# A change to a kernel

A Trainium2 kernel in raw Bass. Each change is traced through the code before it is run; then its result is given, and at the end why.

## The inputs

From the reference program:

~~~python
kernel_name = 'mk_sandwich_d2_jaxref_r8_917bb6'
~~~

The reference program's inputs, by name, type and shape:

~~~text
L0_attn_x: float32 [2, 1024, 256]
L0_attn_wq_codes: float32 [256, 2048]
L0_attn_wq_scales: float32 [8, 2048]
L0_attn_bq: float32 [2048]
L0_attn_wk_codes: float32 [256, 2048]
L0_attn_wk_scales: float32 [8, 2048]
L0_attn_bk: float32 [2048]
L0_attn_wv_codes: float32 [256, 2048]
L0_attn_wv_scales: float32 [8, 2048]
L0_attn_bv: float32 [2048]
L0_attn_wo_codes: float32 [2048, 256]
L0_attn_wo_scales: float32 [64, 256]
L0_attn_bo: float32 [256]
L0_ffn_gate_w: float32 [704, 256]
L0_ffn_up_w: float32 [704, 256]
L0_ffn_down_w: float32 [256, 704]
L0_ffn_gate_s: float32 [704]
L0_ffn_up_s: float32 [704]
L0_ffn_down_s: float32 [256]
L1_attn_w_attn: float32 [256, 768]
L1_attn_b_attn: float32 [768]
L1_attn_w_proj: float32 [256, 256]
L1_attn_b_proj: float32 [256]
L1_ffn_gate_w: float32 [16, 256]
L1_ffn_Wg: float32 [16, 256, 128]
L1_ffn_Wu: float32 [16, 256, 128]
L1_ffn_Wd: float32 [16, 128, 256]
L1_ffn_sWg: float32 [256, 256]
L1_ffn_sWu: float32 [256, 256]
L1_ffn_sWd: float32 [256, 256]
~~~

## The kernel

This version passes the check below. Parts that the changes do not touch are left out, as marked.

~~~python
import itertools
from contextlib import ExitStack
import concourse.bass as bass
from concourse import mybir
F32 = mybir.dt.float32
F32R = mybir.dt.float32r
F16 = mybir.dt.float16
BF16 = mybir.dt.bfloat16
ALU = mybir.AluOpType
ACT = mybir.ActivationFunctionType
AX = mybir.AxisListType
P = 128
BATCH, SEQ, C = 2, 1024, 256
TOK = BATCH * SEQ
TT = TOK // P
KC = C // P
NB = 512
GT = NB // P
# ... lines 19 to 30 left out
    def __init__(self, sem, base=0):
        self.sem, self.base, self.n = sem, base, 0
# ... lines 33 to 42 left out
class Stage:
# ... lines 44 to 47 left out
    def halves(self, n, shape):
        return [self.sb(f"{n}_{h}", shape, F32R) for h in ("hi", "lo")]
    def sem(self, n):
        return self.ctx.enter_context(self.nc.semaphore(f"{self.name}_{n}"))
# ... lines 52 to 57 left out
    for kt in range(KC):
# ... lines 59 to 87 left out
class Norm:
    groups = TT // GT
    EARLIER, LATER = slice(0, GT // 2), slice(GT // 2, GT)
    sizes = dict(stats=TT * 6, mean_var=TT * 2, power=GT, veps=TT, neg_mean=TT, rstd=TT, offset=TT)
    def __init__(self, nc, ctx, k, name, *, x=None, load=False, out=None, bank=0, room, ahead=0):
        self.nc, self.k, self.x, self.load, self.out, self.bank = nc, k, x, load or x is None, out, bank
        self.ahead, self.meanwhile = ahead, nothing
        self.done = dict(gpsimd=ahead, scalar=ahead, vector=ahead)
        self.scalings = 0
        self.lag = 0 if x is None else 2
        st = Stage(nc, ctx, name)
        small, at = {}, 0
        for n, size in self.sizes.items():
            small[n] = room[:, at:at + size]
            at += size
        self.stats = small["stats"].rearrange("p (t n) -> p t n", t=TT)
        self.mean_var = small["mean_var"].rearrange("p (t n) -> p t n", t=TT)
        self.power, self.veps, self.neg_mean, self.rstd = (small[n] for n in ("power", "veps", "neg_mean", "rstd"))
        self.offset = small["offset"]
        self.loaded = [st.sem(f"loaded{g}") for g in range(self.groups if x is None else 2 * int(load))]
        self.own, self.pool_own = (st.sem(n) for n in ("own", "pool_own"))
        if x is not None:
            self.acc_stats, self.acc_ready, self.acc_normed = (st.sem(n) for n in ("acc_stats", "acc_ready", "acc_normed"))
        if out is None:
            self.x_stats, self.x_ready, self.x_normed = (st.sem(n) for n in ("x_stats", "x_ready", "x_normed"))
            self.turned, self.hi_done, self.lo_done = (st.sem(n) for n in ("turned", "hi_done", "lo_done"))
        else:
            self.stored = st.sem("stored")
        if x is not None:
            self.x_final = st.sem("x_final")
        self.link = Count(self.own)
    def tiles(self, g):
        return range(g * GT, (g + 1) * GT)
    def part(self, a, g):
        return a[:, g * GT:(g + 1) * GT, :]
# ... lines 123 to 128 stand in the diff
                self.load_x(sp, g)
        if self.out is not None:
            rows = self.out.rearrange("(g t p) c -> g p t c", t=GT, p=P)
            for g in range(self.groups - 1):
                sp.wait_ge(self.x_final, g + 1)
                sp.dma_start(rows[g], self.part(self.x, g)).then_inc(self.stored, 16)
            for n, tiles in enumerate((self.LATER, self.EARLIER)):
                sp.wait_ge(self.x_final, self.groups + n)
                sp.dma_start(rows[self.groups - 1][:, tiles, :], self.part(self.x, self.groups - 1)[:, tiles, :]).then_inc(self.stored, 16)
# ... lines 138 to 140 left out
    def scale_and_offset(self, pool, g, stats, ready):
        n = self.scalings
        self.scalings += 1
        cols = slice(g * GT, (g + 1) * GT)
        pool.wait_ge(stats, g + 1)
        mean, var = (self.mean_var[:, cols, which] for which in range(2))
# ... lines 147 to 152 left out
    def early_gpsimd(self, pool, g):
        if self.x is not None:
# ... lines 155 to 157 left out
    def scale_x(self, pool, g):
        if self.out is None:
            self.scale_and_offset(pool, g, self.x_stats, self.x_ready)
# ... lines 161 to 163 left out
    def gpsimd(self, pool):
        if not self.done["gpsimd"]:
            self.prepare(pool)
        for g in range(self.done["gpsimd"], self.groups):
# ... lines 168 to 170 left out
    def statistics(self, dve, src, g, ready, parts=range(3)):
        nc, link = self.nc, self.link
        tiles = list(self.tiles(g))
        for part in parts:
            if part < 2:
                for t in tiles[part * GT // 2:(part + 1) * GT // 2]:
                    link.inc(nc.vector.bn_stats(self.stats[:, t, :], src[:, t, :]))
            else:
                link.wait(dve)
                for t in tiles:
                    ins = nc.vector.bn_aggr(self.mean_var[:, t, :], self.stats[:, t, :])
                ins.then_inc(ready, 1)
    def normalise(self, src, g, done, of=slice(0, GT)):
        for t in self.tiles(g)[of]:
            ins = self.nc.scalar.activation(self.k.acc[:, t, :], src[:, t, :], ACT.Identity, bias=self.offset[:, t:t + 1],
                                            scale=self.rstd[:, t:t + 1])
        ins.then_inc(done, 1)
    def add(self, dve, g):
        if self.x is None:
            dve.wait_ge(self.loaded[g], 16)
        elif self.load and g == self.groups - 1:
            dve.wait_ge(self.loaded[1], 16)
        elif self.load:
            dve.wait_ge(self.loaded[0], 16 * max(self.ahead, g + 1))
        if self.x is not None:
            dve.wait_ge(self.acc_normed, g + 1)
            x = self.part(self.x, g)
            self.nc.vector.tensor_tensor(x, x, self.part(self.k.acc, g), ALU.add).then_inc(self.x_final, 1)
    def piece(self, dve, what, g, part):
        if what == "acc":
            self.statistics(dve, self.k.acc, g, self.acc_stats, (part,))
        elif what == "x":
            dve.wait_ge(self.x_final, g + 1)
            self.statistics(dve, self.x, g, self.x_stats, (part,))
        else:
            dve.wait_ge(self.acc_normed, g + 1)
            tiles = slice(part * GT // 2, (part + 1) * GT // 2)
            x = self.part(self.x, g)[:, tiles, :]
            ins = self.nc.vector.tensor_tensor(x, x, self.part(self.k.acc, g)[:, tiles, :], ALU.add)
            if part:
                ins.then_inc(self.x_final, 1)
    def stats_x(self, dve, g):
        if self.out is None:
            if self.x is not None:
                dve.wait_ge(self.x_final, g + 1)
            self.statistics(dve, self.k.acc if self.x is None else self.x, g, self.x_stats)
    def add_up(self, dve, g):
        self.add(dve, g)
        self.stats_x(dve, g)
    def stats_acc(self, dve, g):
        self.statistics(dve, self.k.acc, g, self.acc_stats)
    def scale_acc(self, pool, g):
        self.scale_and_offset(pool, g, self.acc_stats, self.acc_ready)
    def normalise_acc(self, act, g):
        act.wait_ge(self.acc_ready, g + 1)
        self.normalise(self.k.acc, g, self.acc_normed)
    def early_vector(self, dve, g):
        if self.x is not None:
            self.stats_acc(dve, g)
        if g >= self.ahead + self.lag:
            self.add_up(dve, g - self.lag)
    def early_scalar(self, act, g):
        if self.x is not None:
# ... lines 234 to 236 left out
    def add_gpsimd(self, pool, g):
        pool.wait_ge(self.acc_normed, g + 1)
        x = self.part(self.x, g)
        self.nc.gpsimd.tensor_tensor(x, x, self.part(self.k.acc, g), ALU.add).then_inc(self.x_final, 1)
# ... lines 241 to 244 left out
    def finish_vector(self, dve):
# ... lines 246 to 257 left out
        nc.vector.tensor_tensor(x, x, self.part(self.k.acc, g)[:, self.EARLIER, :], ALU.add).then_inc(self.x_final, 1)
# ... lines 259 to 270 left out
    def banks(self, g):
        return self.k.psum[:, self.bank + g % 2 * KC:self.bank + (g % 2 + 1) * KC, :]
    def columns(self, half, g, kts):
        return self.k.xT[half][:, kts, g * NB:(g + 1) * NB]
    def turn(self, pe, g, banks, kts=range(KC)):
        pe.wait_ge(self.x_normed, g + 1)
        for n, kt in enumerate(kts):
            for j, t in enumerate(self.tiles(g)):
                ins = self.nc.tensor.transpose(banks[:, n, j * P:(j + 1) * P],
                                               self.k.acc[:, t, kt * P:(kt + 1) * P], self.k.ident[:])
        return ins
    def take_hi(self, act, g, banks, kts=range(KC)):
        self.nc.scalar.activation(self.columns(0, g, slice(kts[0], kts[-1] + 1)), banks, ACT.Copy).then_inc(self.hi_done, len(kts))
    def take_turned(self, act, g):
        act.wait_ge(self.turned, g + 1)
        self.take_hi(act, g, self.banks(g))
    def take_lo(self, dve, g, banks, kts=range(KC)):
        dve.wait_ge(self.hi_done, g * KC + kts[-1] + 1)
        cols = slice(kts[0], kts[-1] + 1)
        self.nc.vector.tensor_tensor(self.columns(1, g, cols), banks, self.columns(0, g, cols).bitcast(F32),
                                     ALU.subtract).then_inc(self.lo_done, len(kts))
    def tensor(self, pe):
        if self.out is None:
            for g in range(self.groups):
# ... lines 295 to 298 left out
                self.turn(pe, g, self.banks(g)).then_inc(self.turned, 1)
# ... lines 300 to 327 left out
HP = 2
WO = HP * C
ST = SEQ // P
QG = ST // GT
BATCH_GROUPS = TT // GT // BATCH
def attention0_stage(nc, k, name, ins, after, mlp):
    scale = float(D0) ** -0.5
    passes = H0 // HP
    nq = KC * HP * D0
# ... lines 337 to 348 left out
    SCALE_Q, MULTIPLY = 10, {12: 0, 13: 1, 18: 2, 28: 3}
# ... lines 350 to 389 left out
        for part in range(2):
# ... lines 391 to 393 left out
    def uses_of(m, slot):
        found = []
        for kind, unit, per_pass in (("qk", qk_unit(slot), QK), ("out", out_unit(m, slot), OUTS), ("v", v_unit(m, slot), V)):
            if unit is not None and there(m, unit, per_pass):
# ... lines 398 to 416 left out
        at = ring_place(m, kind, unit) - 2
# ... lines 418 to 421 left out
    with ExitStack() as ctx:
        st = Stage(nc, ctx, name)
        staged = k.x[:].rearrange("p t c -> p (t c)")
        qk_codes_in, qk_scales_in, v_in, wo_in = (staged[:, n * 2 * nq:(n + 1) * 2 * nq] for n in range(4))
        codes = [qk_codes_in[:, 0:nq], qk_codes_in[:, nq:], v_in[:, 0:nq], wo_in[:, 0:nq]]
        scales = [qk_scales_in[:, 0:nq], qk_scales_in[:, nq:], v_in[:, nq:], wo_in[:, nq:]]
# ... lines 428 to 440 left out
        norm = Norm(nc, ctx, k, "norm0", room=v_whole[:, ST - 2:, :].rearrange("p t d -> p (t d)"))
# ... lines 442 to 449 left out
        def sem(n):
            own_sems.append(nc.alloc_semaphore(f"{name}_{n}"))
            return own_sems[-1]
# ... lines 453 to 457 left out
            sem(n) for n in ("multiplied", "w_hi_done", "wo_hi_done", "scale_set", "split"))
        qk_full, qk_hi_done, qk_done = (sem(n) for n in ("qk_full", "qk_hi_done", "qk_done"))
        v_full, v_taken, v_hi_done, v_done = (sem(n) for n in ("v_full", "v_taken", "v_hi_done", "v_done"))
        score_full, max_ready, exp_done, turned = (sem(n) for n in ("score_full", "max_ready", "exp_done", "turned"))
        stored = [sem(f"stored{n}") for n in range(STORES)]
        fetched = [sem(f"fetched{n}") for n in range(2)]
# ... lines 464 to 469 stand in the diff
        flipped, flip_taken, flip_lo_done = sem("flipped"), sem("flip_taken"), sem("flip_lo_done")
        block = ctx.enter_context(nc.Block())
        scores = lambda tile: k.psum[:, tile % 2 * 2:tile % 2 * 2 + 2, :]
        o_bank = lambda group: k.psum[:, 4 + group % 2, :]
        by_query = lambda a: a.rearrange("p (a t n) -> p t a n", a=NSQ, n=SQ)
        in_runs = lambda a: a.rearrange("p (t a n) -> p t a n", a=NSQ, n=SQ)
# ... lines 476 to 482 left out
        def probT_part(part, kt):
            group, j = part // GT, part % GT
            hi, lo = probT_hi[:, j, kt % 2, :, :, :], probT_lo[:, group % 2, :, :, kt, :]
            return [hi.rearrange("p a t n -> p (a t n)"), lo.rearrange("p a t n -> p (a t) n")]
        def part_pair(part):
            group, j = part // GT, part % GT
            lo = probT_lo[:, group % 2, :, :, 2 * j:2 * j + 2, :].rearrange("p a t k n -> p (a t) k n")
            return probT_hi[:, j, :, :, :, :].rearrange("p k a t n -> p (a t) k n"), lo
        in_tiles = lambda a: a.rearrange("p (at n) -> p at n", n=SQ)
        flip_home = v_whole[:].rearrange("p t d -> p (t d)").rearrange("p (k a t n) -> p k a t n", k=ST, a=NSQ, t=len(FLIPPED))
        def tile_of_pair(part, t):
            group, j = part // GT, part % GT
            lo = probT_lo[:, group % 2, :, t, 2 * j:2 * j + 2, :]
            return probT_hi[:, j, :, :, t, :].rearrange("p k a n -> p a k n"), lo
        def split_lo(engine, part, done):
            hi, lo = part_pair(part)
            engine.tensor_tensor(lo, f32(lo), f32(hi), ALU.subtract).then_inc(done, 1)
# ... lines 500 to 516 left out
        def v_piece(piece):
            head, p = piece // 2 % 2, piece % 2
            return slice(p * GT, (p + 1) * GT), head_cols(head)
        @block.sync
        def _(sp):
            def weights_of(m, cols):
                return ins["w_qkvo"][bass.ds(m, 1)].squeeze(0)[:, cols]
            def load_weights(m, first_col, some, done):
                cols = slice(first_col, first_col + some)
                sp.dma_start(staged[:, cols], weights_of(m, cols)).then_inc(done, 16)
            def load_bias(m, done):
                sp.dma_start(bias_all[:], ins["b_qkv"][bass.ds(m, 1)].squeeze(0)).then_inc(done, 16)
            def set_acc(t):
                sp.dma_start(k.acc[:, t, :], ins["bo"].partition_broadcast(P)).then_inc(acc_set, 16)
            def next_weights(m, what):
                if what == "qk codes":
# ... lines 533 to 536 left out
                    load_weights(m + 1, 0, 2 * nq, landed_qk)
                elif what == "qk scales":
                    load_weights(m + 1, 2 * nq, 2 * nq, landed_qk)
# ... lines 540 to 542 left out
                elif what == "v":
                    load_weights(m + 1, 4 * nq, 2 * nq, landed_v)
                else:
                    wait(sp, wo_ready, m, 2, 2)
                    load_weights(m + 1, 6 * nq, 2 * nq, landed_o)
            def next_stage(what):
                if what == "x 0":
                    sp.wait_ge(wqk_ready, 2 * (passes - 1))
                    after.load_x(sp, 0)
                elif what == "x 1":
                    after.load_x(sp, 1)
# ... lines 554 to 556 left out
                else:
                    sp.wait_ge(wo_ready, 2 * passes)
                    mlp.load_first(sp)
            def store(m, tile):
# ... lines 561 to 563 left out
                sp.wait_ge(turned, group * GT + (tile % GT + 1))
# ... lines 565 to 572 left out
            def between(m, tile):
                if first(m) and tile in SET_ACC:
                    sp.wait_ge(norm.turned, norm.groups)
# ... lines 576 to 581 left out
            def exchange(m):
                for group in range(GROUPS):
                    tiles = range(group * GT, (group + 1) * GT)
                    for t in tiles[:3]:
# ... lines 586 to 588 left out
                    for t in tiles[:2]:
                        fetch(m, t)
                    if not flips(m, tiles[3]):
                        store(m, tiles[3])
                    between(m, tiles[3])
                    for t in tiles[2:]:
                        if not flips(m, t):
                            fetch(m, t)
            def load_rest():
# ... lines 598 to 605 stand in the diff
            load_weights(0, nq, nq, landed_first)
            load_weights(0, 3 * nq, nq, landed_first)
            load_bias(0, landed_first)
            for g in range(QG, norm.groups):
                norm.load_x(sp, g)
            load_weights(0, 4 * nq, 2 * nq, landed)
            load_weights(0, 6 * nq, 2 * nq, landed)
            sp.wait_ge(norm.turned, QG)
# ... lines 614 to 621 left out
        flat = lambda t: t[:].rearrange("p a b c -> p (a b c)")
        qk_codes = qk_codes_in.rearrange("p (x k n) -> p x k n", x=2, k=KC)
        head_cols = lambda head: slice(head * D0, (head + 1) * D0)
# ... lines 625 to 627 left out
        def _(pool):
# ... lines 629 to 632 left out
            def first_weights():
# ... lines 634 to 638 left out
                norm.scale_x(pool, QG)
                pool.wait_ge(landed, 2 * 16)
                values = slice(2 * nq, 3 * nq)
                nc.gpsimd.tensor_tensor(codes[2], codes[2], scales[2], ALU.mult).then_inc(split, 1)
                pool.wait_ge(split, 1)
                nc.gpsimd.tensor_tensor(flat(w[0])[:, values], codes[2], one[:].broadcast_to([P, nq]), ALU.mult).then_inc(split, 1)
                pool.wait_ge(split, 2)
                nc.gpsimd.tensor_tensor(flat(w[1])[:, values], codes[2], f32(flat(w[0])[:, values]), ALU.subtract).then_inc(wv_ready, 1)
                for g in range(QG + 1, norm.groups):
# ... lines 648 to 656 left out
            def weights(m, at):
                if not last(m):
                    if at == SCALE_Q:
                        wait(pool, landed_qk, m, 3 * 16, 3 * 16)
                        nc.gpsimd.tensor_tensor(scales[0], scales[0], scale_row[:].broadcast_to([P, nq]),
                                                ALU.mult).then_inc(split, 1)
                    if at in MULTIPLY:
                        which = MULTIPLY[at]
                        if which == 0:
                            wait(pool, split, m, 1, 5)
                        elif which > 1:
                            wait(pool, (landed_v, landed_o)[which - 2], m, 16, 16)
                        nc.gpsimd.tensor_tensor(codes[which], codes[which], scales[which], ALU.mult).then_inc(multiplied, 1)
                    if at in QK_LO:
# ... lines 671 to 673 left out
                        hi, lo = (by_row(h[:, 0:2, :, head_cols(head)]) for h in w)
                        nc.gpsimd.tensor_tensor(lo, by_row(qk_codes[:, :, :, head_cols(head)]), f32(hi), ALU.subtract)
# ... lines 676 to 678 left out
                    if at == V_LO:
                        wait(pool, w_hi_done, m, 3, 2)
                        wait(pool, v_taken, m, V, V)
                        values = slice(2 * nq, 3 * nq)
                        nc.gpsimd.tensor_tensor(flat(w[1])[:, values], codes[2], f32(flat(w[0])[:, values]), ALU.subtract)
# ... lines 684 to 694 left out
            def slot(m, at):
                part = at + 1 - WEIGH_AT
                if first(m) and part == 0:
                    pool.wait_ge(early_hi, 1)
                    hi, lo = probT_part(part, 0)
                    nc.gpsimd.tensor_tensor(lo, f32(lo), f32(in_tiles(hi)), ALU.subtract).then_inc(early_lo, 1)
                    pool.wait_ge(hi_done, 1)
                    hi, lo = probT_part(part, 1)
                    nc.gpsimd.tensor_tensor(lo, f32(lo), f32(in_tiles(hi)), ALU.subtract).then_inc(lo_done, 1)
                elif there(m, part, PARTS):
                    wait(pool, hi_done, m, PARTS, part + 1)
                    if with_flips(m, part):
                        for t in range(GT - len(FLIPPED)):
                            hi, lo = tile_of_pair(part, t)
                            ins = nc.gpsimd.tensor_tensor(lo, f32(lo), f32(hi), ALU.subtract)
# ... lines 710 to 713 left out
                if piece is not None and there(m, piece, V_PIECES):
# ... lines 715 to 731 left out
        def _(pe):
# ... lines 733 to 740 left out
            def project_qk(m, unit):
                b, head, which, c = qk_part(m, unit)
                cols = head_cols(head)
                tokens = slice(b * SEQ + c * NB, b * SEQ + (c + 1) * NB)
# ... lines 745 to 749 left out
                project(nc, ring_bank(m, "qk", unit), lambda kt: [h[:, which, kt, cols] for h in w],
# ... lines 751 to 815 left out
            def slot(m, at):
                if there(m, at + 1, TILES):
                    score(m, at + 1)
                if first(m) and at in TURN_AT:
                    g = TURN_AT[at]
                    if g > QG:
                        pe.wait_ge(norm.lo_done, g * KC)
                    norm.turn(pe, g, turn_banks(g)).then_inc(norm.turned, 1)
# ... lines 824 to 828 left out
                    flip(tile)
                if last(m) and at in TURN_X:
                    g = TURN_X[at]
                    pe.wait_ge(flip_lo_done, GT)
                    after.turn(pe, g, last_turn_banks(g)).then_inc(after.turned, 1)
                if last(m) and at in FIRST_PRODUCTS:
                    mlp.first_product(pe, FIRST_PRODUCTS[at], after.lo_done, first_lo_done)
# ... lines 836 to 847 stand in the diff
            project_qk(0, 2)
            project_qk(0, 3)
            each_slot(pe, slot)
        @block.scalar
        def _(act):
            def take_qk(m, unit):
                b, head, which, c = qk_part(m, unit)
                wait(act, qk_full, m, QK, unit + 1)
                to = (q, key)[which][0][:, head, c * NB:(c + 1) * NB]
                nc.scalar.activation(to, ring_bank(m, "qk", unit), ACT.Identity,
                                     bias=bias_qk[:, which * HP + head:which * HP + head + 1]).then_inc(qk_hi_done, 1)
            def exp(m, tile):
                wait(act, max_ready, m, TILES, tile + 1)
                wait(act, turned, m, TILES, tile - 1)
# ... lines 862 to 869 left out
            def probT_take(m, part):
# ... lines 871 to 875 left out
                if with_flips(m, part):
                    for t in range(GT - len(FLIPPED)):
                        hi, lo = tile_of_pair(part, t)
                        nc.scalar.activation(hi, f32(lo), ACT.Copy)
# ... lines 880 to 884 left out
                if first(m) and part == 0:
                    hi, lo = probT_part(part, 0)
                    nc.scalar.activation(in_tiles(hi), f32(lo), ACT.Copy).then_inc(early_hi, 1)
                    hi, lo = probT_part(part, 1)
                    nc.scalar.activation(in_tiles(hi), f32(lo), ACT.Copy).then_inc(hi_done, 1)
                    return
                hi, lo = part_pair(part)
                nc.scalar.activation(hi, f32(lo), ACT.Copy).then_inc(hi_done, 1)
# ... lines 893 to 902 left out
            def weights(m, at):
                if not last(m):
# ... lines 905 to 910 left out
                    if at == V_HI:
                        wait(act, multiplied, m, 4, 3)
                        wait(act, v_full, m, V, V)
                        nc.scalar.activation(flat(w[0])[:, 2 * nq:3 * nq], codes[2], ACT.Copy).then_inc(w_hi_done, 1)
# ... lines 915 to 919 left out
            def slot(m, at):
# ... lines 921 to 925 left out
                if first(m) and at in TAKE_AT:
                    g = TAKE_AT[at]
                    act.wait_ge(norm.turned, g + 1)
                    norm.take_hi(act, g, turn_banks(g))
                unit = qk_unit(at)
                if unit is not None and there(m, unit, QK):
# ... lines 932 to 934 left out
                if first(m) and at == 0:
                    norm.normalise_x(act, QG + 1)
                piece = v_split_at(m, at)
                if piece is not None and there(m, piece, V_PIECES):
# ... lines 939 to 941 left out
                if last(m):
# ... lines 943 to 945 left out
                        after.normalise_x(act, NORM_X[at])
                    if at == min(FIRST_HI):
                        nc.scalar.activation(neg_max[:, 0:1], neg_max[:, 0:1], ACT.Silu)
                    if at in FIRST_HI:
                        mlp.first_hi(act, FIRST_HI[at], first_scaled, first_hi)
                    if at in TAKE_X:
                        g = TAKE_X[at]
# ... lines 953 to 963 stand in the diff
            each_slot(act, slot)
        @block.vector
        def _(dve):
            steps = norm.link
            def first_weights(which):
                at = slice(which * nq, (which + 1) * nq)
                hi, lo = (flat(h)[:, at] for h in w)
                dve.wait_ge(landed_first if which else consts, 3 * 16)
# ... lines 972 to 977 stand in the diff
                wait(dve, qk_hi_done, m, QK, unit + 1)
                hi, lo = (h[:, head, c * NB:(c + 1) * NB] for h in (q, key)[which])
                nc.vector.scalar_tensor_tensor(
                    out=lo, in0=ring_bank(m, "qk", unit),
                    scalar=bias_qk[:, which * HP + head:which * HP + head + 1],
                    in1=f32(hi), op0=ALU.add, op1=ALU.subtract).then_inc(qk_done, 1)
# ... lines 984 to 995 left out
            def turn_prob(m, tile):
                wait(dve, exp_done, m, TILES, tile + 1)
                wait(dve, stored[(tile - 2) % STORES], m, 16 * TILES // STORES, 16 * ((tile - 2) // STORES + 1))
                nc.vector.transpose(turned_prob[:, tile % 2, :], prob[:, tile % 2, :]).then_inc(turned, 1)
# ... lines 1000 to 1006 left out
            def flip_lo(part):
                dve.wait_ge(hi_done, (passes - 1) * PARTS + part + 1)
                j = part % GT
                for tile in FLIPPED:
                    hi, lo = tile_of_pair(part, tile % GT)
                    whole = scores(tile)[:, j // 2, j % 2 * 2 * P:(j % 2 + 1) * 2 * P].rearrange("p (k a n) -> p a k n", k=2, a=NSQ)
                    ins = nc.vector.tensor_tensor(lo, whole, f32(hi), ALU.subtract)
# ... lines 1014 to 1017 left out
            def invert(m, group):
                cols = slice(group % GT * GT, (group % GT + 1) * GT)
                nc.vector.reciprocal(over_total[:, cols], total[:, cols]).then_inc(inverted, 1)
            def add_up(m, unit):
                group, part = unit // 2, unit % 2
                b, c = group // GT % BATCH, group % QG
                if part == 0:
                    wait(dve, inverted, m, GROUPS, group + 1)
                wait(dve, out_full, m, OUTS, unit + 1)
                bank = ring_bank(m, "out", unit)
                for j in range(2):
                    t = part * 2 + j
                    to, at = k.acc[:, b * ST + c * GT + t, :], group % GT * GT + t
                    so_far = k.acc[:, (b + 1) * ST - 1, :] if first(m) and group in (0, 1, GT) else to
                    add = nc.vector.scalar_tensor_tensor(out=to, in0=bank[:, j * C:(j + 1) * C], scalar=over_total[:, at:at + 1],
                                                         in1=so_far, op0=ALU.mult, op1=ALU.add)
                add.then_inc(added, 1)
            def slot(m, at):
# ... lines 1036 to 1045 left out
                if first(m) and at in TAKE_AT:
                    norm.take_lo(dve, TAKE_AT[at], turn_banks(TAKE_AT[at]))
# ... lines 1048 to 1051 left out
                for kind, unit in uses_of(m, at):
                    (take_qk_lo if kind == "qk" else take_v if kind == "v" else add_up)(m, unit)
                for tile in TAKE_FLIP.get(at, ()) if last(m) else ():
                    take_flip(tile)
                if last(m):
                    if at in STATS_ACC:
                        g = STATS_ACC[at]
                        dve.wait_ge(added, (passes - 1) * OUTS + (6 if g == 0 else 8))
                        after.stats_acc(dve, g)
                    if at in ADD_X:
                        after.add(dve, ADD_X[at])
                    if at in STATS_X:
                        after.stats_x(dve, STATS_X[at])
                    if at == SCALE_MLP:
# ... lines 1066 to 1079 stand in the diff
            each_slot(dve, slot)
            mlp.scale_third(dve)
    nc.clear_and_free_semaphores(own_sems)
    nc.all_engine_barrier()
def f32(ap):
    return ap.bitcast(F32)
class Mlp0:
    def __init__(self, nc, ctx, k, w_dram, scales_dram, out_scale):
        st = Stage(nc, ctx, "mlp0_in")
# ... lines 1089 to 1096 left out
        self.w_first = [self.lending.enter_context(nc.sbuf_tensor(f"mlp0_w_first_{h}", [P, 3, KC, HP * D0], F32R, side="right"))
                        for h in ("hi", "lo")]
# ... lines 1099 to 1101 left out
    def load_first(self, sp):
        sp.dma_start(self.first_part, self.w_dram[0]).then_inc(self.landed[0], 16)
        sp.dma_start(self.first_row, self.out_scale.partition_broadcast(P)).then_inc(self.landed[0], 16)
        sp.dma_start(self.scales[:], self.scales_dram.rearrange("s p n -> p s n")).then_inc(self.landed[0], 16)
# ... lines 1106 to 1116 left out
    def scale_first(self, dve, done):
        dve.wait_ge(self.landed[0], 48)
        dve.wait_ge(self.landed[1], 16)
        for part in (self.first_part, self.second_part):
            self.scale_down(part, self.first_row).then_inc(done, 1)
    def first_hi(self, act, e, scaled, done):
        act.wait_ge(scaled, e + 1)
        self.nc.scalar.activation(self.first_halves[0][:, e, :], (self.first_part, self.second_part)[e], ACT.Copy).then_inc(done, 1)
    def first_lo(self, pool, hi_done, done):
        for e, part in enumerate((self.first_part, self.second_part)):
            pool.wait_ge(hi_done, e + 1)
            self.nc.gpsimd.tensor_tensor(self.first_halves[1][:, e, :], part, f32(self.first_halves[0][:, e, :]),
                                         ALU.subtract).then_inc(done, 1)
    def first_product(self, pe, which, x_done, w_done):
        if which == 0:
            pe.wait_ge(x_done, KC)
            pe.wait_ge(w_done, 1)
        first_col = which * self.cols_up
        project(self.nc, self.k.psum[:, which, :],
# ... lines 1136 to 1140 left out
    def block(self, before, after, early):
# ... lines 1142 to 1149 left out
        sides = (slice(0, P // 2), slice(P // 2, P))
# ... lines 1151 to 1166 left out
        with self.lending, ExitStack() as ctx:
# ... lines 1168 to 1183 left out
            last_sums = lambda bank: k.acc[:, TT - GT + bank * GT // 2:TT - GT + (bank + 1) * GT // 2, :].rearrange("p t n -> p (t n)")
# ... lines 1185 to 1201 left out
            def _(pe):
                def turn(norm, kind, g):
                    wait_slot(pe, (kind, g))
                    norm.turn(pe, g, slot((kind, g))).then_inc(norm.turned, 1)
                def gate_up(s):
# ... lines 1207 to 1214 left out
                    banks = slot(("step", s))
                    gates = lambda kt: weights(slice(kt * IM, (kt + 1) * IM))
                    ups = lambda kt: weights(slice(cols_up + kt * IM, cols_up + (kt + 1) * IM))
                    if narrow(s):
                        for half, (cols_of, full) in enumerate(((gates, gate_full), (ups, up_full))):
                            at = slice(c * NB + half * HALF_NB, c * NB + (half + 1) * HALF_NB)
                            project(nc, banks[:, half, 0:HALF_NB], cols_of, lambda kt: [h[:, kt, at] for h in k.xT]).then_inc(full, 1)
                        return
                    project(nc, banks[:, 0, :], gates, x).then_inc(gate_full, 1)
                    project(nc, banks[:, 1, :], ups, x).then_inc(up_full, 1)
# ... lines 1225 to 1272 left out
            def _(act):
# ... lines 1274 to 1302 left out
                def take_hi(norm, kind, g):
                    act.wait_ge(norm.turned, g + 1)
                    norm.take_hi(act, g, slot((kind, g)))
# ... lines 1306 to 1414 left out
class Moe:
# ... lines 1416 to 1418 left out
        st = Stage(nc, ctx, "moe")
        self.nc, self.k, self.w_dram, self.router_dram, self.norm, self.final = nc, k, w_dram, router_dram, norm, final
# ... lines 1421 to 1487 left out
        waits = {at.start // P: count for count, at in self.parts_of(p)}
# ... lines 1489 to 1516 left out
    def turn(self, pe, g):
        self.norm.turn(pe, g, self.k.psum[:, self.aux[0]:self.aux[1] + 1, :]).then_inc(self.norm.turned, 1)
# ... lines 1519 to 1550 left out
        for count, at in self.parts_of(p):
# ... lines 1552 to 1559 left out
    def logits_of(self, b, bank):
        tiles = self.tiles(b)
        return self.k.psum[:, bank, tiles.start * N_EXPERT:tiles.stop * N_EXPERT]
    def sigmoid_of(self, dve, b, bank):
# ... lines 1564 to 1566 left out
        self.nc.vector.reciprocal(self.score[:, self.tiles(b), :].rearrange("p t e -> p (t e)"), scores).then_inc(self.score_ready, 1)
    def sigmoid(self, act, b, bank):
        tiles = slice(b * TT // BATCH, (b + 1) * TT // BATCH)
# ... lines 1570 to 1573 left out
    def scalar(self, act, p):
# ... lines 1575 to 1583 left out
        if p in self.TAKE_HI:
            act.wait_ge(self.norm.turned, self.TAKE_HI[p] - BATCH_GROUPS + 1)
# ... lines 1586 to 1592 left out
    def split_lo(self, pool, v, part):
        cols = self.part_cols[part]
        pool.wait_ge(self.w_hi_done[part], v + 1)
        hi, lo = (self.half_of(half, v, cols) for half in range(2))
        self.nc.gpsimd.tensor_tensor(lo, self.staged[v % self.STAGED][:, cols], f32(hi), ALU.subtract).then_inc(self.w_ready[part], 1)
# ... lines 1598 to 1600 left out
        for count, at in self.parts_of(p):
# ... lines 1602 to 1625 left out
        for count, at in self.parts_of(p):
            self.nc.vector.tensor_tensor(self.hidden[p % 2][:, at], self.k.psum[:, self.slots[p % 2][1], at], self.gate_act[p % 2][:, at],
                                         ALU.mult).then_inc(self.prod_done, 1)
    def add_up(self, dve, p):
        e, c, v = self.steps[p]
        for j in range(GT):
            if j % 2 == 0:
                dve.wait_ge(self.down_full, 2 * p + j // 2 + 1)
            t = c * GT + j
            by, acc = self.weigh[:, e * TT + t:e * TT + t + 1], self.k.acc[:, t, :]
            if e == 0:
                ins = self.nc.vector.tensor_scalar(acc, self.down_tile(j), by, None, ALU.mult)
            else:
                ins = self.nc.vector.scalar_tensor_tensor(out=acc, in0=self.down_tile(j), scalar=by, in1=acc,
                                                          op0=ALU.mult, op1=ALU.add)
            if j % 2:
                ins.then_inc(self.acc_done, 1)
    def tiles(self, b):
        return slice(b * TT // BATCH, (b + 1) * TT // BATCH)
    def find_best(self, dve, b):
        dve.wait_ge(self.score_ready, b + 1)
        tiles = self.tiles(b)
        for t in range(tiles.start, tiles.stop):
            self.link.inc(self.nc.vector.max(self.best[:, t, :], self.score[:, t, :]))
    def take_best(self, dve, b):
        self.link.wait(dve)
        tiles = self.tiles(b)
        for t in range(tiles.start, tiles.stop):
            self.link.inc(self.nc.vector.match_replace(self.rest[:, t, :], self.best[:, t, :], self.score[:, t, :], -1.0))
    def weigh_best(self, dve, b):
        nc, link, tiles = self.nc, self.link, self.tiles(b)
# ... lines 1657 to 1695 left out
ROWS = 64
# ... lines 1697 to 1699 left out
def attention1_stage(nc, k, name, ins, mlp, previous, before, after, moe):
# ... lines 1701 to 1765 left out
    SECOND_BANKS_FROM = 18
# ... lines 1767 to 1770 left out
    for step, job in in_order:
        base = 4 if step >= SECOND_BANKS_FROM else 6
        if job[0] == "max":
            banks = (base, base + 1)
        else:
            banks = (base + sum(j[0] != "max" and (t >= SECOND_BANKS_FROM) == (step >= SECOND_BANKS_FROM)
# ... lines 1777 to 1820 left out
    with ExitStack() as ctx:
        st = Stage(nc, ctx, name)
# ... lines 1823 to 1844 left out
        rows = lambda h: slice(h % 2 * ROWS, (h % 2 + 1) * ROWS)
        chunk = lambda c: slice(c * NB, (c + 1) * NB)
        batch_of = lambda half: half // passes
        flat = lambda a: a.rearrange("p a b -> p (a b)")
# ... lines 1849 to 1906 left out
        def take_stack(act, of, c, part, misc):
            pair, which = divmod(part, 2)
# ... lines 1909 to 1928 left out
        def take_shift(dve, half, c, fills):
# ... lines 1930 to 1932 left out
            hi, lo = (places.rearrange("p t i (pair part) -> p t pair i part", part=2)[:, :, :, :, n] for n in range(2))
# ... lines 1934 to 1944 left out
            nc.vector.tensor_copy(hi, by_pair(of_tile)).then_inc(peak_done, 1)
            dve.wait_ge(peak_done, 3 * half + (1 if c == 0 else 3))
            nc.vector.tensor_tensor(lo, by_pair(of_tile), f32(hi), ALU.subtract).then_inc(shift_ready, 1)
# ... lines 1948 to 1951 left out
        class Early:
# ... lines 1953 to 1964 left out
            def gpsimd(self, pool, step):
                if step == 6:
                    split_weights(pool, 0)
                if step == 9:
                    pool.wait_ge(wv_landed, 32)
                    nc.gpsimd.tensor_tensor(flat(wv[0][:]), wv_in[:], one[:].broadcast_to([P, KC * C]), ALU.mult).then_inc(split, 1)
                if step == 11:
                    pool.wait_ge(split, 2)
                    nc.gpsimd.tensor_tensor(flat(wv[1][:]), wv_in[:], f32(flat(wv[0][:])), ALU.subtract).then_inc(wv_ready, 1)
                if step == 12:
                    nc.gpsimd.tensor_tensor(flat(wp[0][:]), wp_in[:], one[:].broadcast_to([P, passes // 2 * C]), ALU.mult).then_inc(split, 1)
                if step == 14:
                    pool.wait_ge(split, 3)
                    nc.gpsimd.tensor_tensor(flat(wp[1][:]), wp_in[:], f32(flat(wp[0][:])), ALU.subtract).then_inc(wp_ready, 1)
# ... lines 1979 to 1992 left out
            def tensor(self, pe, step, when):
                for job in early_jobs.get(step, ((), ()))[when]:
                    kind, n, part = job
                    self.wait_banks(pe, had_before[job])
                    banks = [k.psum[:, bank, :] for bank in early_bank[job]]
# ... lines 1998 to 2000 left out
                    elif kind == "project":
                        project_qk(pe, 0, n, banks[0]).then_inc(misc_full, 1)
# ... lines 2003 to 2008 left out
                    else:
                        place_shift(pe, 0, n, banks[0]).then_inc(misc_full, 1)
# ... lines 2011 to 2022 left out
            def vector(self, dve, step, when):
# ... lines 2024 to 2031 left out
                for job in early_jobs.get(step, ((), ()))[when]:
                    kind, n, part = job
                    banks = [k.psum[:, bank, :] for bank in early_bank[job]]
# ... lines 2035 to 2071 left out
        for fill in range(first_fill, HALVES * HALF_FILLS):
            turn = fill - first_fill
# ... lines 2074 to 2114 left out
        def make_y(eng, tensor_tensor, of, c, parts=range(2)):
            done = splits(of, c) - (4 if of % 2 else 1)
# ... lines 2117 to 2121 left out
            if 0 in parts:
                tensor_tensor(factor, o[:, c, :], factor, ALU.mult).then_inc(y_split, 1)
                eng.wait_ge(y_split, done + 1)
# ... lines 2125 to 2130 left out
            eng.wait_ge(y_split, done + 2)
            tensor_tensor(y[0][:], factor, one[:].broadcast_to([P, NB]), ALU.mult).then_inc(y_split, 1)
            eng.wait_ge(y_split, done + 3)
# ... lines 2134 to 2152 left out
        def _(pool):
            def take_v(half):
                m, tiles = half % passes, slice(batch_of(half) * ST, (batch_of(half) + 1) * ST)
# ... lines 2156 to 2494 left out
def build(nc, ins, out):
    with ExitStack() as ctx:
# ... lines 2497 to 2499 left out
        k.x_dram = ins["x"]
        k.acc = sb("acc_sb", [P, TT, C])
        k.xT = [sb(f"xT_{h}", [P, KC, TOK], F32R) for h in ("hi", "lo")]
        k.ident = sb("ident_sb", [P, P])
        k.psum = ctx.enter_context(nc.psum_tensor("psum", [P, 8, NB], F32))
# ... lines 2505 to 2576 left out
    for which, parts in enumerate(((0, 1, 0), (0, 0, 1))):
        for h, (n, part), d in itertools.product(range(HG), enumerate(parts), range(D1)):
# ... lines 2579 to 2591 left out
~~~

## The check

Each version is built for the chip and then run in the instruction-level simulator with its race detector on. The run must end, and the outputs must be finite and agree with the reference within bounds. A version can fail by a data race, a semaphore race, a deadlock, NaN or inf, wrong values, a read of memory that it has not written, or a refusal by the build. The simulator fills memory that was never written with NaN and refuses most reads of bytes that still belong to an earlier tile. The race detector takes semaphore waits and drains, with what follows from them, as order. Queue order serves between TensorE's matmuls and transposes, except in the row-tile case below; on another engine it does not order a compute instruction's write after an earlier compute instruction's read, whatever the distance. It also counts as data races, when nothing orders them, two engines on one PSUM bank and 32-partition quadrant, reads included; two matmuls from different row tiles of one tiling mode into one bank and quadrant; and two Pool instructions in which different Q7 cores both read or both write the same 16 partitions, the cores being counted from each operand's start partition. A wait on an engine's compute instruction covers its earlier compute instructions. Most reads of SBUF or PSUM bytes last written under another tensor's name are refused, padding included.

## Change 1, to the kernel above

~~~diff
--- before.py
+++ after.py
@@ -123,6 +123,15 @@
     def load_x(self, sp, g):
         rows = self.k.x_dram.rearrange("(g t p) c -> g p t c", t=GT, p=P)
         sp.dma_start(self.part(self.k.acc if self.x is None else self.x, g), rows[g]).then_inc(self.loaded[g if self.x is None else int(g == self.groups - 1)], 16)
+    def load_first(self, sp):
+        rows = self.k.x_dram.rearrange("(g t p) c -> g p t c", t=GT, p=P)
+        for tiles in (self.EARLIER, self.LATER):
+            sp.dma_start(self.part(self.k.acc, 0)[:, tiles, :], rows[0][:, tiles, :]).then_inc(self.loaded[0], 16)
+    def add_up_first(self, dve):
+        dve.wait_ge(self.loaded[0], 16)
+        self.statistics(dve, self.k.acc, 0, self.x_stats, (0,))
+        dve.wait_ge(self.loaded[0], 2 * 16)
+        self.statistics(dve, self.k.acc, 0, self.x_stats, (1, 2))
     def sync(self, sp):
         if self.load:
             for g in range(self.groups):
@@ -464,6 +473,7 @@
         hi_done, lo_done, weighed = (sem(n) for n in ("hi_done", "lo_done", "weighed"))
         o_hi_done, o_done, out_full, added, inverted = (
             sem(n) for n in ("o_hi_done", "o_done", "out_full", "added", "inverted"))
+        half_turned = sem("half_turned")
         first_scaled, first_hi, first_lo_done = (sem(n) for n in ("first_scaled", "first_hi", "first_lo_done"))
         idle_set = sem("idle_set")
         early_hi, early_lo = sem("early_hi"), sem("early_lo")
@@ -598,8 +608,8 @@
                 for tile in range(TILES - len(FLIPPED) - 2, TILES - len(FLIPPED)):
                     sp.wait_ge(stored[tile % STORES], passes * GROUPS * 16)
                 mlp.load_home(sp)
-            for g in range(QG):
-                norm.load_x(sp, g)
+            norm.load_first(sp)
+            norm.load_x(sp, 1)
             sp.dma_start(k.ident[:], ins["ident"]).then_inc(consts, 16)
             load_weights(0, 0, nq, consts)
             load_weights(0, 2 * nq, nq, consts)
@@ -836,12 +846,14 @@
             pe.wait_ge(idle_set, 1)
             idle_products(IDLE_AT_FIRST)
             pe.wait_ge(consts, 3 * 16)
-            norm.turn(pe, 0, norm.banks(0)).then_inc(norm.turned, 1)
+            norm.turn(pe, 0, norm.banks(0)[:, 0:1, :], (0,)).then_inc(half_turned, 1)
+            norm.turn(pe, 0, norm.banks(0)[:, 1:2, :], (1,)).then_inc(norm.turned, 1)
             idle_products(IDLE_THEN)
             pe.wait_ge(first_w, 1)
             pe.wait_ge(norm.lo_done, KC)
             project_qk(0, 0)
-            norm.turn(pe, 1, norm.banks(1)).then_inc(norm.turned, 1)
+            norm.turn(pe, 1, norm.banks(1)[:, 0:1, :], (0,)).then_inc(half_turned, 1)
+            norm.turn(pe, 1, norm.banks(1)[:, 1:2, :], (1,)).then_inc(norm.turned, 1)
             pe.wait_ge(first_w, 2)
             project_qk(0, 1)
             pe.wait_ge(norm.lo_done, QG * KC)
@@ -953,11 +965,17 @@
                         act.wait_ge(after.turned, g + 1)
                         after.take_hi(act, g, last_turn_banks(g))
             norm.normalise_x(act, 0)
-            norm.take_turned(act, 0)
+            act.wait_ge(half_turned, 1)
+            norm.take_hi(act, 0, norm.banks(0)[:, 0:1, :], (0,))
+            act.wait_ge(norm.turned, 1)
+            norm.take_hi(act, 0, norm.banks(0)[:, 1:2, :], (1,))
             norm.normalise_x(act, 1)
             act.wait_ge(scale_set, 5)
             take_qk(0, 0)
-            norm.take_turned(act, 1)
+            act.wait_ge(half_turned, 2)
+            norm.take_hi(act, 1, norm.banks(1)[:, 0:1, :], (0,))
+            act.wait_ge(norm.turned, 2)
+            norm.take_hi(act, 1, norm.banks(1)[:, 1:2, :], (1,))
             for unit in range(1, 4):
                 take_qk(0, unit)
             norm.normalise_x(act, QG)
@@ -972,6 +990,9 @@
                 steps.step(dve, nc.vector.scalar_tensor_tensor(out=codes[which], in0=codes[which], scalar=1.0 if which else scale,
                                                                in1=scales[which], op0=ALU.mult, op1=ALU.mult))
                 steps.step(dve, nc.vector.tensor_copy(hi, codes[which]))
+            def first_weights_lo(which):
+                at = slice(which * nq, (which + 1) * nq)
+                hi, lo = (flat(h)[:, at] for h in w)
                 nc.vector.tensor_tensor(lo, codes[which], f32(hi), ALU.subtract).then_inc(first_w, 1)
             def take_qk_lo(m, unit):
                 b, head, which, c = qk_part(m, unit)
@@ -1066,14 +1087,18 @@
                         mlp.scale_first(dve, first_scaled)
                     if at in TAKE_X:
                         after.take_lo(dve, TAKE_X[at], last_turn_banks(TAKE_X[at]))
-            for g in range(QG):
-                norm.add_up(dve, g)
+            norm.add_up_first(dve)
+            norm.add_up(dve, 1)
             first_weights(0)
+            first_weights_lo(0)
             first_weights(1)
-            norm.take_lo(dve, 0, norm.banks(0))
+            for kt in range(KC):
+                norm.take_lo(dve, 0, norm.banks(0)[:, kt:kt + 1, :], (kt,))
+            first_weights_lo(1)
             norm.add_up(dve, QG)
             take_qk_lo(0, 0)
-            norm.take_lo(dve, 1, norm.banks(1))
+            for kt in range(KC):
+                norm.take_lo(dve, 1, norm.banks(1)[:, kt:kt + 1, :], (kt,))
             for unit in range(1, 4):
                 take_qk_lo(0, unit)
             norm.add_up(dve, QG + 1)
~~~

### Trace

1. The hunks, in order.
 - `Norm.load_first` issues two DMAs, tiles 0:2 then 2:4 of group 0 into `k.acc`, each adding 16 to `loaded[0]`. `add_up_first` waits for 16, runs `statistics` part 0, waits for 32, then runs parts 1 and 2.
 - `half_turned` is a new semaphore from `sem(...)`.
 - Sync: `load_first(sp)` and `load_x(sp, 1)` replace the loop over `range(QG)`.
 - Tensor: `turn` for groups 0 and 1 is split by kt. The first half increments `half_turned`, the second `norm.turned`.
 - Scalar: `take_turned` becomes two waits and two `take_hi` calls per group.
 - Vector: the lo subtraction of `first_weights` moves into `first_weights_lo`.
 - Vector: the prologue is reordered, and `take_lo` is split by kt.

2. Tiles of the first hunk. `GT = NB // P = 4`, so `EARLIER` is 0:2 and `LATER` is 2:4. `self.part(self.k.acc, 0)[:, tiles, :]` is [128, 2, 256], and `rows[0][:, tiles, :]` has the same shape. `statistics` with part 0 takes `tiles[0:2]`, with part 1 `tiles[2:4]`. Part 2 runs `link.wait(dve)` and four `bn_aggr`, the last with `then_inc(ready, 1)`. Thus `x_stats` rises once for group 0, as `scale_and_offset` expects with `pool.wait_ge(stats, g + 1)`. The slices and counts agree.

3. Can the wait for 16 be met by something other than the first DMA? The writes are `sp.dma_start(self.part(self.k.acc, 0)[:, tiles, :], rows[0][:, tiles, :]).then_inc(self.loaded[0], 16)`, run for `EARLIER` and at once for `LATER`, with no wait on sync between them. Both are in flight together on the one semaphore. The first reader is `dve.wait_ge(self.loaded[0], 16)` followed by `bn_stats` of tiles 0 and 1.

4. The increment is not one event. The Trainium skill's DMA page says a DMA's 16 is made of separate +1 writes from the SDMA engines that share it, and that with two DMAs in flight on one semaphore the wait for 16·(k+1) can pass before DMA k has fully landed, because DMA k+1's early completions fill the count. Each side here has 128 partitions as its slowest dimension, so k is 16. If 15 engines finish the first DMA and one of them also finishes its share of the second, `loaded[0]` reads 16 while eight partitions of tiles 0 and 1 are still unwritten. The wait for 16 can therefore be met by different increments. The second wait, for 32, needs every increment and is sound.

5. Is something else ordering the two DMAs? Both are issued on sync, but the same skill page says that two DMAs through one engine or queue are not ordered in completion. `load_first` has no wait inside. Nothing between the two iterations closes the gap, so the suspicion stands.

6. How do the other printed waits use shared DMA semaphores? `consts` carries ident and two weight loads and is waited for at `3 * 16`. `landed` is waited for at `2 * 16` after two loads, and `landed[0]` in `scale_first` at 48 after three. Those are full totals. The other stage's `add` uses `16 * max(self.ahead, g + 1)`, a form whose value depends on an `ahead` not printed, so it neither supports nor refutes the finding. Before the change `norm.loaded` had one DMA per semaphore: `loaded[g if self.x is None ...]`. The partial wait on `loaded[0]` is new.

7. `load_x(sp, 1)` adds 16 to `loaded[1]`, and `norm.add_up(dve, 1)` waits in `add` for `loaded[1]` at 16. One DMA, one wait: sound. Group 0 is no longer waited for through `add`, so the old 16 threshold is not reused there in the printed lines.

8. Split transposes. `norm` has `bank=0`, so `banks(0)` is banks 0 and 1, and `banks(1)` is banks 2 and 3. In `turn`, kts (0,) writes `banks[:, 0, ...]` of the slice 0:1, which is bank 0. Kts (1,) with the slice 1:2 writes bank 1. Scalar waits `half_turned >= 1` and reads bank 0 while TensorE writes bank 1; the PSUM page of the Trainium skill forbids sharing a bank and quadrant, and these are different banks. It then waits `norm.turned >= 1` before bank 1. Group 1 uses 2 for both semaphores, on banks 2 and 3. TensorE transposes complete in program order, so `turned` also covers the first half for those waiting to overwrite `k.acc`.

9. `take_hi` with one kt increments `hi_done` by `len(kts)` = 1. `take_lo` waits for `g * KC + kts[-1] + 1`: 1 and 2 for group 0, then 3 and 4 for group 1. On `hi_done >= 1` VectorE reads bank 0 while ScalarE may read bank 1; again separate banks. `lo_done` reaches 2 and then 4, which are `KC` and `QG * KC` as TensorE waits (`QG` being 2 for four groups in two batches). The destinations `columns(half, g, slice(kt, kt+1))` are [128, 1, 512], matching the bank slices.

10. `first_weights_lo(0)` reads `codes[0]` and `hi`, each written under `steps.step`, whose body is left out; its name and use in the chain match the earlier order. `first_weights_lo(1)` now follows `take_lo` for group 0. Can this stall? TensorE needs `first_w >= 1` and `lo_done >= 2` for `project_qk(0, 0)`; both come without any later TensorE work. `take_lo` needs `hi_done`, which needs only the group 0 transposes, issued ahead of `first_w`. `first_w >= 2` is required only after the group 1 transposes. No cycle appears in the printed lines.

11. `half_turned` is allocated with the other own semaphores and cleared by `clear_and_free_semaphores(own_sems)`. It has one producer engine and a distinct threshold per group. No fault there.

12. Weighing. The single fault is the `loaded[0]` wait at 16 against two unordered DMAs that both add to that semaphore. It exists on every schedule as a wait that different increments can meet, and it is reached at the very start of the VectorE prologue. The possible stale read of tiles 0 and 1 is its consequence. The forecast is that the race detector reports a semaphore race on `loaded[0]`.

Verdict before the run: it fails with a semaphore race (chance of passing: 5 in 100).

### Result

The version failed with a semaphore race.

~~~text
SemaphoreRace: DVE (I-4920) waits for semaphore $150 norm0_loaded0 >= 16, which can be met by SP (I-52) (incremented it to 16) and also by SP (I-53) (incremented it to 32): on hardware the wait may pass after either.
~~~

## Trying a fix

Steps 4 and 12 found this fault. $150 norm0_loaded0 is `loaded[0]`; SP I-52 and I-53 are the EARLIER and LATER DMAs of `load_first`, and DVE I-4920 is the wait for 16 in `add_up_first`. Each half needs its own semaphore.

~~~diff
--- before.py
+++ after.py
@@ -106,4 +106,6 @@
         self.offset = small["offset"]
         self.loaded = [st.sem(f"loaded{g}") for g in range(self.groups if x is None else 2 * int(load))]
+        if x is None:
+            self.loaded_later = st.sem("loaded_later")
         self.own, self.pool_own = (st.sem(n) for n in ("own", "pool_own"))
         if x is not None:
@@ -126,10 +128,10 @@
     def load_first(self, sp):
         rows = self.k.x_dram.rearrange("(g t p) c -> g p t c", t=GT, p=P)
-        for tiles in (self.EARLIER, self.LATER):
-            sp.dma_start(self.part(self.k.acc, 0)[:, tiles, :], rows[0][:, tiles, :]).then_inc(self.loaded[0], 16)
+        for tiles, done in ((self.EARLIER, self.loaded[0]), (self.LATER, self.loaded_later)):
+            sp.dma_start(self.part(self.k.acc, 0)[:, tiles, :], rows[0][:, tiles, :]).then_inc(done, 16)
     def add_up_first(self, dve):
         dve.wait_ge(self.loaded[0], 16)
         self.statistics(dve, self.k.acc, 0, self.x_stats, (0,))
-        dve.wait_ge(self.loaded[0], 2 * 16)
+        dve.wait_ge(self.loaded_later, 16)
         self.statistics(dve, self.k.acc, 0, self.x_stats, (1, 2))
     def sync(self, sp):
~~~

Each semaphore now receives one DMA of 16, so either wait for 16 can be met only by the DMA whose tiles are read next, and both halves stay split. The new risks are one more semaphore in the pool and a left-out line that might wait on `loaded[0]` for all of group 0. The split transposes and the reordered VectorE prologue may also hide a second fault, but their printed counts agree, so a pass is likely. Chance of passing: 88 in 100.

The patched version passed the check.

The run confirms that a separate semaphore for the `LATER` DMA clears the race; it does not test a chip, since the patched version was not run on one. The patch cures the fault, adds no wait and gives up only one more semaphore. "Each half needs its own semaphore" is too strong: a wait on sync between the two DMAs would also close it, at the cost of their overlap. No printed place shows the same slip.

## Why change 1 failed

The deciding rule is the check's: a wait for a count must not be satisfiable by different unordered increments. The Trainium skill's DMA page gives the hardware ground and reports stale partitions observed on trn2 from such sharing, so a chip could be harmed too: `bn_stats` could read tiles 0 and 1 before their rows arrive. Before the change, group 0 was one DMA through `load_x` with one full-count wait.

The trace in hindsight. Steps 3 to 5 decided it and hold. The passing run of the patched version also shows the split transposes, `half_turned` and the reordered VectorE prologue accepted together by the check; none was tested alone.

Step 6 set aside a wait whose `ahead` value is not printed, and step 10 rested on the left-out body of `steps.step`; neither carried the verdict. Step 10 also did not show the wait that orders `first_weights_lo(1)` after its `hi` copy. The trace named no second fault, and none appeared once the first was mended.

To carry over. When one DMA load is split in two so that a consumer can start on the first part, check that a wait below the combined count is not placed on a semaphore both in-flight DMAs increment.
